# A change to a kernel

A Trainium2 kernel in raw Bass. Each change is traced through the code before it is run; then its result is given, and at the end why.

## The inputs

From the reference program:

~~~python
kernel_name = 'mk_seq_preln_d1_jaxref_r4_848234'
_drawn_inputs = setup_inputs
def setup_inputs(seed: int=0):
    np.random.seed(seed)
    _w = jnp.asarray
    def _L0_attn_setup():
        import jax, jax.numpy as jnp
        import numpy as np
        N_EMBD = 256
        N_HEAD = 16
        HEAD_DIM = N_EMBD // N_HEAD
        LATENT_DIM = N_EMBD // 2
        B, T = (4, 512)
        key = jax.random.key(seed)
        ks = jax.random.split(key, 5)
        def init(k, fan_in, fan_out):
            bound = 1.0 / np.sqrt(fan_in)
            return jax.random.uniform(k, (fan_in, fan_out), jnp.float32, -bound, bound)
        return {'x': jax.random.normal(ks[0], (B, T, N_EMBD), jnp.float32), 'Wc_down': init(ks[1], N_EMBD, LATENT_DIM), 'Wq_up': init(ks[2], LATENT_DIM, N_EMBD), 'Wkv_up': init(ks[3], LATENT_DIM, 2 * HEAD_DIM), 'Wc_proj': init(ks[4], N_EMBD, N_EMBD)}
    _L0_attn_in = _L0_attn_setup()
    def _L0_ffn_setup():
        import jax, jax.numpy as jnp
        import numpy as np
        B, S, N_EMBD = (4, 1024, 256)
        HIDDEN = 4 * N_EMBD
        M_BITS_FC = 3
        M_BITS_PROJ = 3
        BLOCK_K = 32
        def block_quant(v, m_bits, bk):
            *lead, K = v.shape
            vb = v.reshape(*lead, K // bk, bk)
            amax = jnp.max(jnp.abs(vb), axis=-1, keepdims=True)
            tiny = jnp.asarray(2.0 ** (-126), v.dtype)
            e = jnp.floor(jnp.log2(jnp.maximum(amax, tiny)))
            scale = jnp.exp2(e - m_bits)
            q = jnp.round(vb / scale) * scale
            q = vb + jax.lax.stop_gradient(q - vb)
            return q.reshape(v.shape)
        def lowprec_linear(x, w, b, m_bits, bk):
            xq = block_quant(x, m_bits, bk)
            wq = block_quant(w, m_bits, bk)
            return jnp.einsum('bsk,nk->bsn', xq, wq) + b
        key = jax.random.key(seed)
        k0, k1, k2 = jax.random.split(key, 3)
        x = jax.random.normal(k0, (B, S, N_EMBD), jnp.float32)
        w_fc = jax.random.normal(k1, (HIDDEN, N_EMBD), jnp.float32) * (1.0 / np.sqrt(N_EMBD))
        b_fc = jnp.zeros((HIDDEN,), jnp.float32)
        w_proj = jax.random.normal(k2, (N_EMBD, HIDDEN), jnp.float32) * (1.0 / np.sqrt(HIDDEN))
        b_proj = jnp.zeros((N_EMBD,), jnp.float32)
        return {'x': x, 'w_fc': w_fc, 'b_fc': b_fc, 'w_proj': w_proj, 'b_proj': b_proj}
    _L0_ffn_in = _L0_ffn_setup()
    _d = {'L0_attn_x': _L0_attn_in['x'], 'L0_attn_Wc_down': _L0_attn_in['Wc_down'], 'L0_attn_Wq_up': _L0_attn_in['Wq_up'], 'L0_attn_Wkv_up': _L0_attn_in['Wkv_up'], 'L0_attn_Wc_proj': _L0_attn_in['Wc_proj'], 'L0_ffn_w_fc': _L0_ffn_in['w_fc'], 'L0_ffn_b_fc': _L0_ffn_in['b_fc'], 'L0_ffn_w_proj': _L0_ffn_in['w_proj'], 'L0_ffn_b_proj': _L0_ffn_in['b_proj']}
    _x0 = _d['L0_attn_x']
    _d['L0_attn_x'] = jax.random.normal(jax.random.fold_in(jax.random.key(seed), 1), (8, 1024, 256), dtype=_x0.dtype)
    del _x0
    return _d
def setup_inputs(seed=0):
    import zlib
    import numpy as np
    out = dict(_drawn_inputs(seed))
    spreads = {'L0_ffn_b_fc': (0.0, 0.1), 'L0_ffn_b_proj': (0.0, 0.1)}
    factors = {}
    for name, (base, spread) in spreads.items():
        noise = np.random.default_rng([zlib.crc32(name.encode()), seed]).standard_normal(out[name].shape)
        drawn = base * np.exp(spread * noise) if base else spread * noise
        out[name] = jnp.asarray(drawn.astype(out[name].dtype))
    for name, factor in factors.items():
        out[name] = (out[name] * factor).astype(out[name].dtype)
    return out
~~~

## The kernel

This version passes the check below. Parts that the changes do not touch are left out, as marked.

~~~python
from contextlib import ExitStack
import concourse.bass as bass
from concourse import mybir
F32 = mybir.dt.float32
BF16 = mybir.dt.bfloat16
I32 = mybir.dt.int32
ALU = mybir.AluOpType
ACT = mybir.ActivationFunctionType
AX = mybir.AxisListType
P = 128
B, T, C = 8, 1024, 256
H, D = 16, 16
F = 1024
NT = T // P
CHUNK = 512
NCH = T // CHUNK
KC = C // P
KF = F // P
BLK = 32
MBITS = 3
GROUP = 4
NG = H // GROUP
SCALE = 1.0 / float(D) ** 0.5
EPS = 1e-5
SAFE_SCORE = 80.0
SAFE_PRODUCT = 0.95 * SAFE_SCORE / (D * SCALE)
PAIRS = [(0, 0), (0, 1), (1, 0), (0, 2), (1, 1), (2, 0)]
# ... lines 28 to 33 stand in the diff
P_SLOTS = 5
FREE = 1
LAG = 3
def attention_tiles():
    tiles, units = [], []
    for g in range(NG):
        for c in range(NCH):
            for kb in range((c + 1) * CHUNK // P):
                q0 = max(kb * P, c * CHUNK)
# ... lines 43 to 47 left out
                units.append(dict(g=g, c=c, kb=kb, first=kb == 0, last=kb == (c + 1) * CHUNK // P - 1,
                                  tiles=[n for n, t in enumerate(tiles) if t["unit"] == len(units)]))
    return tiles, units
TILES, UNITS = attention_tiles()
NTILE, NUNIT = len(TILES), len(UNITS)
DIAGS = [n for n, t in enumerate(TILES) if t["diag"]]
NYACC = NG * NCH
PV_AT = [u["tiles"][-1] + LAG for u in UNITS]
# ... lines 56 to 73 stand in the diff
def at(table, slot):
    return [k for k, v in table.items() if v == slot]
def wait(eng, sem, value):
    if isinstance(value, int) and value <= 0:
        return
    eng.wait_ge(sem, value)
def hold(eng, sem, tick, value):
    wait(eng, sem, value)
    eng.sem_inc(tick, 1)
def block_kernel(nc, x, wc_down, wq_up, wkv_up, wc_proj, w_fc, b_fc, w_proj, b_proj, out):
    ctx = ExitStack()
    with ctx:
        def sb(name, shape, dt):
            return ctx.enter_context(nc.sbuf_tensor(name, shape, dt))
        def psum(name, shape, dt=F32):
            return ctx.enter_context(nc.psum_tensor(name, shape, dt))
        def sem(name):
            return ctx.enter_context(nc.semaphore(name))
        ident_f = sb("ident_f", [P, P], F32)
# ... lines 93 to 99 stand in the diff
        wq = sb("wq", [P, H * D], F32)
        wkv = sb("wkv", [P, 2 * D], F32)
        wc = sb("wc", [P, KC, C], F32)
        w_fc_t = sb("w_fc_t", [P, KC, F], BF16)
        w_proj_t = sb("w_proj_t", [P, KF, C], BF16)
        xa = sb("xa", [P, NT, C], F32)
        stats = sb("stats", [P, NT, 6], F32)
        mv = sb("mv", [P, NT, 2], F32)
        rstd = sb("rstd", [P, NT], F32)
        xn_t = sb("xn_t", [P, KC, CHUNK], F32)
        lat_t = sb("lat_t", [P, CHUNK], F32)
        qs = sb("qs", [P, KC, 3, T], BF16)
        q_rest = sb("q_rest", [P, KC, CHUNK], F32)
        ks = sb("ks", [D, 3, T], BF16)
# ... lines 114 to 129 stand in the diff
        rstd2 = sb("rstd2", [P, NT], F32)
        xn2 = sb("xn2", [P, NT, C], F32)
        xq = sb("xq", [P, NT, C], BF16)
        xq_t = sb("xq_t", [P, KC, T], BF16)
        x_exp = sb("x_exp", [P, 2, T // BLK], F32)
        h = sb("h", [P, NT, F], F32)
        hq = sb("hq", [P, 2, F], BF16)
# ... lines 137 to 145 left out
        pj = psum("pj", [P, CHUNK])
        fd = psum("fd", [P, CHUNK])
        fd_b = fd[:, :].bitcast(BF16)
        score_b = [score[:, s, :].bitcast(BF16) for s in range(2)]
        w_in = sem("w_in"); ffw_in = sem("ffw_in"); bias_in = sem("bias_in"); bias3_in = sem("bias3_in")
        pool_const = sem("pool_const"); const_ready = sem("const_ready"); ones_ready = sem("ones_ready")
# ... lines 152 to 162 stand in the diff
        ffn1_mm = sem("ffn1_mm"); gelu_done = sem("gelu_done"); hq_done = sem("hq_done"); out_done = sem("out_done")
        rm_mm = sem("rm_mm"); rm_read = sem("rm_read"); rm_max = sem("rm_max"); rm_split = sem("rm_split")
        rm_tr = sem("rm_tr"); rm_rows = sem("rm_rows"); rm_in = sem("rm_in")
# ... lines 166 to 182 stand in the diff
            return exps.unsqueeze(2).broadcast_to([P, exps.shape[1], BLK])
        def p_view(t, slot):
            n = len(t["heads"])
            return probs[:, slot, 0:n * t["step"]].rearrange("p (n w) -> p n w", n=n)[:, :, 0:t["w"]]
# ... lines 187 to 190 left out
        def run(eng, step):
# ... lines 192 to 196 left out
            step(B, False, False, True)
        @block.sync
        def _(sp):
            sp.sem_inc(out_done, FREE)
            sp.dma_start(xa[:, :, :], x_v[0]).then_inc(x_in, 16)
            sp.dma_start(wd[:, :, :], wc_down.rearrange("(k p) n -> p k n", p=P)).then_inc(w_in, 16)
# ... lines 203 to 239 stand in the diff
                    flag = sp.value_load(safe[0:1, 0:1], min_val=0, max_val=1)
                    with sp.If(flag > 0):
                        sp.sem_inc(rm_in, RM_IN)
# ... lines 243 to 280 stand in the diff
            gp = nc.gpsimd
            gp.memset(ident_f[:, :], 0.0).then_inc(pool_const, 1)
            gp.memset(ident_b[:, :], 0.0).then_inc(pool_const, 1)
            gp.memset(future[:, :], 0.0).then_inc(pool_const, 1)
            gp.memset(ones3[:, :], 0.0).then_inc(pool_const, 1)
            gp.memset(neg_half[:, :], -0.5)
# ... lines 287 to 289 left out
            gp.memset(bias3[:, :], 0.0).then_inc(pool_const, 1)
# ... lines 291 to 296 left out
            gp.memset(ones3[0:3, :], 1.0).then_inc(const_ready, 1)
            def mask(b, n):
                t = TILES[n]
                hold(pool, exp_done, pool_tick, b * NTILE + n + 1)
                v = p_view(t, n % P_SLOTS)[:, :, 0:P]
                gp.affine_select(out=v, in_=v, compare_op=ALU.is_ge, fill=0.0, base=0,
                                 pattern=[[0, len(t["heads"])], [1, P]], channel_multiplier=-1).then_inc(mask_done, 1)
            def inverse_deviation(mv_, rstd_, mv_sem, rstd_sem, c):
                hold(pool, mv_sem, pool_tick, c * NT + NT)
# ... lines 306 to 355 stand in the diff
            run(pool, step)
        @block.scalar
        def _(act):
            def exp_tile(b, n, slot):
                t = TILES[n]
                wait(act, s_mm, b * NTILE + n + 1)
                before = n - P_SLOTS
                unit = TILES[before]["unit"] - NUNIT * (before < 0)
                wait(act, pv_done, b * NUNIT + unit + 1)
                nc.scalar.activation(p_view(t, n % P_SLOTS), score_view(t, slot), ACT.Exp, scale=SCALE).then_inc(exp_done, 1)
            def gelu_tile(a, j, slot):
# ... lines 367 to 373 stand in the diff
                        exp_tile(b, n, pos % 2)
                    else:
                        gelu_tile(b - 1, n, pos % 2)
            run(act, step)
        @block.vector
        def _(dve):
            v = nc.vector
            def exponents(exps, src, done, count):
                v.tensor_reduce(exps, src, AX.X, ALU.max, apply_absolute_value=True).then_inc(done, 1)
                wait(dve, done, count + 1)
                bits = exps.bitcast(I32)
                v.tensor_scalar(bits, bits, EXP_MASK, HALF_BIT, op0=ALU.bitwise_and, op1=ALU.bitwise_or).then_inc(done, 1)
                wait(dve, done, count + 2)
                v.scalar_tensor_tensor(src, bcast(exps), ROUND, src, op0=ALU.mult, op1=ALU.add).then_inc(done, 1)
            def quantise(dst, exps, src, done, count):
                exponents(exps, src, done, count)
                wait(dve, done, count + 3)
                v.scalar_tensor_tensor(dst, bcast(exps), -ROUND, src, op0=ALU.mult, op1=ALU.add).then_inc(done, 1)
            def blocks(ap):
                return ap.rearrange("p (n k) -> p n k", k=BLK)
# ... lines 394 to 413 stand in the diff
                        unit = b * NRM + qb * H + hh
                        dve.wait_ge(rm_max, unit + FREE)
                        dve.wait_ge(rm_mm, unit + 1)
                        if qb:
# ... lines 418 to 426 left out
                v.tensor_tensor(nm_rest[:, :, :], neg_max[:, :, :], nm_parts[:, :, 0, :], op=ALU.subtract).then_inc(rm_split, 1)
# ... lines 428 to 430 left out
                v.tensor_tensor(nm_rest[:, :, :], nm_rest[:, :, :], nm_parts[:, :, 1, :], op=ALU.subtract).then_inc(rm_split, 1)
# ... lines 432 to 434 left out
                v.tensor_copy(nm_t[:, :], score_b[1][0:3 * H, 0:T]).then_inc(rm_rows, 1)
            def no_row_maxima(b):
                dve.sem_inc(rm_read, NRM)
# ... lines 438 to 447 stand in the diff
                if kind == "T":
                    v.tensor_copy(xn_t[:, piece[2], :], pj[:, :]).then_inc(pj_read, 1)
                elif kind == "LAT":
# ... lines 451 to 466 stand in the diff
                                  pj[:, 0:4 * D].rearrange("p (j d) -> p j d", d=D)).then_inc(pj_read, 1)
                else:
                    v.tensor_reduce(bound[0:1, 0:2], pj[0:1, 0:2 * P].rearrange("a (n p) -> a n p", n=2), AX.X,
                                    ALU.max).then_inc(pj_read, 1)
                    wait(dve, pj_read, c * N_PROJECT + N_PROJECT)
                    v.tensor_tensor(bound[0:1, 2:3], bound[0:1, 0:1], bound[0:1, 1:2], op=ALU.mult).then_inc(flag_done, 1)
                    wait(dve, flag_done, 3 * c + 1)
                    v.tensor_scalar(bound[0:1, 3:4], bound[0:1, 2:3], SAFE_PRODUCT, None, op0=ALU.is_le).then_inc(flag_done, 1)
                    wait(dve, flag_done, 3 * c + 2)
                    v.tensor_copy(safe[0:1, 0:1], bound[0:1, 3:4]).then_inc(flag_done, 1)
            def feed_piece(a, piece):
                wait(dve, fd_mm, a * N_FEED + FEED.index(piece) + 1)
                kind, n = piece
# ... lines 480 to 497 left out
            def quantise_x(a, u):
                wait(dve, xn2_done, a * NT + 4 * u + 4)
                half = slice(4 * u, 4 * u + 4)
                quantise(blocks(xq[:, half, :].rearrange("p j c -> p (j c)")), x_exp[:, u, :],
                         blocks(xn2[:, half, :].rearrange("p j c -> p (j c)")), xq_done, a * 8 + 4 * u)
            def quantise_h(a, j):
                wait(dve, gelu_done, a * NT + j + 1)
                if j >= 2:
                    wait(dve, fd_mm, a * N_FEED + FEED.index(("HT", j - 2)) + 1)
                quantise(blocks(hq[:, j % 2, :]), h_exp[:, j % 2, :], blocks(h[:, j, :]), hq_done, (a * NT + j) * 4 + FREE)
            def copy_y(b, n):
# ... lines 509 to 520 stand in the diff
                    v.bn_stats(stats[:, j, :], xa[:, j, :]).then_inc(ln1_stats, 1)
                if i == NT // 2 - 1:
                    hold(dve, ln1_stats, dve_tick, c * NT + NT)
# ... lines 524 to 533 stand in the diff
                    wait(dve, s_mm, b * NTILE)
                    v.tensor_copy(k_rows[0:MAXROW, :], k_next[:, :]).then_inc(k_ready, 1)
                    hold(dve, flag_done, dve_tick, 3 * b + 3)
# ... lines 537 to 541 left out
                for s in range(NTILE):
                    if attend and s == LAG:
                        wait(dve, pv_done, b * NUNIT)
                        wait(dve, pj_read, (b + 1) * N_PROJECT)
                        v.tensor_copy(v_ones[:, :, 0:D], v_next[:, :, :]).then_inc(v_ready, 1)
                    if project:
                        for piece in at(PROJECT_AT, s):
# ... lines 549 to 559 stand in the diff
                            quantise_h(b - 1, QUANT_H_AT.index(s))
                    for n, u in enumerate(UNITS):
                        if attend and u["last"] and PV_AT[n] == s:
                            copy_y(b, n)
                        if feed and u["last"] and PV_AT[n] - NTILE == s:
                            copy_y(b - 1, n)
                    for m in range(KC):
                        if attend and RECIP_AT[m] == s:
                            reciprocals(b, m)
                        if feed and RECIP_AT[m] - NTILE == s:
                            reciprocals(b - 1, m)
            run(dve, step)
        @block.tensor
# ... lines 573 to 597 stand in the diff
                    with pe.Fori(0, H) as hh:
                        pe.wait_ge(rm_read, b * NRM + qb * H + hh + FREE)
                        nk = qb * P + P
                        for k0 in range(0, nk, CHUNK):
                            k1 = min(nk, k0 + CHUNK)
                            last = mm(score[:, 0, k0:k1], q_rows[0:MAXROW, hh, qb * P:qb * P + P],
                                      k_rows[0:MAXROW, k0:k1], start=True, stop=True)
                        last.then_inc(rm_mm, 1)
                hold(pe, rm_split, pe_tick, 5 * b + 5)
                for qb in range(NT):
                    last = transpose(score_b[1][0:3 * H, qb * P:qb * P + P],
                                     nm_parts[:, qb, :, :].rearrange("p s h -> p (s h)"), ident_b[:, :])
                last.then_inc(rm_tr, 1)
                wait(pe, rm_rows, b + 1)
# ... lines 612 to 625 stand in the diff
                if kind == "S":
                    wait(pe, exp_done, b * NTILE + n + 1)
                else:
                    wait(pe, gelu_done, b * NT - NT + n + 1)
            def products(b, n):
                u = UNITS[n]
                e = u["g"] * NCH + u["c"]
                wait(pe, exp_done, b * NTILE + u["tiles"][-1] + 1)
                masks = sum(d <= u["tiles"][-1] for d in DIAGS)
                if TILES[u["tiles"][-1]]["diag"]:
# ... lines 636 to 640 left out
                for i in u["tiles"]:
                    t = TILES[i]
                    q = t["q0"] - t["c"] * CHUNK
                    for k, j in enumerate(t["heads"]):
                        last = mm(yacc[32 * j:32 * j + 32, e % 2, q:q + t["w"]], v_ones[:, u["kb"], :],
                                  p_view(t, i % P_SLOTS)[:, k, :], start=u["first"], stop=u["last"])
                last.then_inc(pv_done, 1)
            def project_piece(c, piece):
                idx = c * N_PROJECT + PROJECT.index(piece)
                wait(pe, pj_read, idx)
                kind = piece[0]
                if kind == "T":
                    _, u, k = piece
                    wait(pe, xn_done, c * NT + 4 * u + 4)
                    for i in range(4):
                        last = transpose(pj[:, i * P:i * P + P], xa[:, 4 * u + i, k * P:k * P + P], ident_f[:, :])
                elif kind == "LAT":
                    for k in range(KC):
                        last = mm(pj[:, :], wd[:, k, :], xn_t[:, k, :], start=k == 0, stop=k == KC - 1)
                elif kind == "Q":
                    last = mm(pj[:, :], wq[:, piece[2] * P:piece[2] * P + P], lat_t[:, :], start=True, stop=True)
                elif kind == "K":
                    last = mm(pj[0:D, :], wkv[:, 0:D], lat_t[:, :], start=True, stop=True)
                elif kind == "V":
                    for i in range(4):
                        last = mm(pj[:, i * D:i * D + D], lat_t[:, i * P:i * P + P], wkv[:, D:2 * D], start=True, stop=True)
# ... lines 667 to 671 left out
            def feed_piece(a, piece):
# ... lines 673 to 681 left out
                elif kind == "XT":
                    wait(pe, xq_done, a * 8 + 4 * n + 4)
                    for k in range(KC):
                        for i in range(4):
                            last = transpose(fd_b[:, k * CHUNK + i * P:k * CHUNK + i * P + P],
                                             xq[:, 4 * n + i, k * P:k * P + P], ident_b[:, :])
                elif kind == "HT":
                    wait(pe, hq_done, (a * NT + n) * 4 + 4 + FREE)
                    for k in range(KF):
                        last = transpose(fd_b[:, k * P:k * P + P], hq[:, n % 2, k * P:k * P + P], ident_b[:, :])
                else:
                    mm(fd[:, 0:C], ones3[:, :], bias3[:, F:F + C], start=True, stop=False)
                    for k in range(KF):
                        last = mm(fd[:, 0:C], hq_t[:, n % 2, k, :], w_proj_t[:, k, :], start=False, stop=k == KF - 1)
                last.then_inc(fd_mm, 1)
            def hidden(b, j, slot, user):
# ... lines 698 to 700 left out
                for half in range(2):
                    o = score[:, slot, half * CHUNK:(half + 1) * CHUNK]
                    cols = slice(half * CHUNK, (half + 1) * CHUNK)
                    mm(o, ones3[:, :], bias3[:, cols], start=True, stop=False)
                    for k in range(KC):
                        last = mm(o, xq_t[:, k, j * P:j * P + P], w_fc_t[:, k, cols], start=False, stop=k == KC - 1)
                last.then_inc(ffn1_mm, 1)
            def step(b, project, attend, feed):
# ... lines 709 to 717 left out
                users = [("S", NTILE - 2 - NTILE), ("S", NTILE - 1 - NTILE)] + order
                pos = {x: i for i, x in enumerate(order)}
                for s in range(NTILE):
                    if attend:
                        i = pos["S", s]
                        scores(b, s, i % 2, users[i])
# ... lines 724 to 729 stand in the diff
                        if s == FFN1_AT:
                            for j in range(NT):
                                i = pos["G", j]
                                hidden(b, j, i % 2, users[i])
                    for n in range(NUNIT):
                        if attend and PV_AT[n] == s:
# ... lines 736 to 756 left out
~~~

## The check

Each version is built for the chip and then run in the instruction-level simulator with its race detector on. The run must end, and the outputs must be finite and agree with the reference within bounds. A version can fail by a data race, a semaphore race, a deadlock, NaN or inf, wrong values, a read of memory that it has not written, or a refusal by the build. The simulator fills memory that was never written with NaN and refuses most reads of bytes that still belong to an earlier tile. The race detector takes semaphore waits and drains, with what follows from them, as order. Queue order serves between TensorE's matmuls and transposes, except in the row-tile case below; on another engine it does not order a compute instruction's write after an earlier compute instruction's read, whatever the distance. It also counts as data races, when nothing orders them, two engines on one PSUM bank and 32-partition quadrant, reads included; two matmuls from different row tiles of one tiling mode into one bank and quadrant; and two Pool instructions in which different Q7 cores both read or both write the same 16 partitions, the cores being counted from each operand's start partition. A wait on an engine's compute instruction covers its earlier compute instructions. Most reads of SBUF or PSUM bytes last written under another tensor's name are refused, padding included.

## Change 1, to the kernel above

~~~diff
--- before.py
+++ after.py
@@ -28,6 +28,7 @@
 NP_ = len(PAIRS)
 MAXROW = NP_ * D
 KROWS = MAXROW + 3
+PART3 = 2 * D
 EXP_MASK = 0x7F800000
 HALF_BIT = 0x00400000
 ROUND = float(2 ** (23 - MBITS))
@@ -56,18 +57,22 @@
 Y_AT = [PV_AT[n] for n, u in enumerate(UNITS) if u["last"]]
 PROJECT = [("T", 0, 0), ("T", 0, 1), ("LAT", 0), ("Q", 0, 0), ("Q", 0, 1), ("K", 0), ("V", 0),
            ("T", 1, 0), ("T", 1, 1), ("LAT", 1), ("Q", 1, 0), ("Q", 1, 1), ("K", 1), ("V", 1), ("FLAG",)]
-PROJECT_AT = dict(zip(PROJECT, [14, 15, 17, 19, 20, 23, 24, 31, 33, 36, 39, 42, 45, 48, 58]))
+PROJECT_AT = dict(zip(PROJECT, [12, 13, 15, 18, 20, 22, 24, 31, 33, 36, 39, 42, 45, 48, 53]))
 FEED = [("PROJ", t) for t in range(NT // 2)] + [("XT", u) for u in range(2)]
 FEED += [x for j in range(NT) for x in (("HT", j), ("F2", j))]
-FEED_AT = dict(zip(FEED, [8, 9, 10, 11, 21, 22] + [x for j in range(NT) for x in (30 + 6 * j, 33 + 6 * j)]))
-FFN1_AT = 25
-QUANT_X_AT = [18, 19]
-QUANT_H_AT = [27 + 6 * j for j in range(NT)]
+FEED_AT = dict(zip(FEED, [15, 16, 17, 18, 25, 26] + [x for j in range(NT) for x in (34 + 6 * j, 37 + 6 * j)]))
+FFN1_AT = 28
+QUANT_X_AT = [22, 23]
+QUANT_H_AT = [29 + 6 * j for j in range(NT)]
 LN1_AT = [4, 5, 6, 7]
-NORM1_AT = [8, 9, 10, 11]
-NORM2_AT = [13, 14, 15, 16]
-RECIP_AT = [Y_AT[3] + 3, Y_AT[7] + 3]
-AMAX_AT = 53
+RSTD1_AT, NORM1_AT = 8, [10, 11]
+AMAX_AT = 50
+RSTD2_AT, NORM2_AT = 19, [20, 21]
+RECIP_AT = [Y_AT[3] + 5, Y_AT[7] + 5]
+SCALE_AT = [Y_AT[3] + 11, Y_AT[7] + 11]
+WEIGHT_QUANT_AT = [9, 12]
+WEIGHTS = [(w, i) for w in ("fc", "proj") for i in range(2)]
+WEIGHTS_AT = dict(zip(WEIGHTS, [18, 21, 24, 27]))
 N_PROJECT, N_FEED = len(PROJECT), len(FEED)
 def ring(attend, feed):
     return [x for n in range(NTILE) for x in [("S", n)] * attend + [("G", j) for j in range(NT) if n == FFN1_AT] * feed]
@@ -93,7 +98,7 @@
         ident_b = sb("ident_b", [P, P], BF16)
         future = sb("future", [P, P], F32)
         neg_half = sb("neg_half", [P, NT], F32)
-        zero_rows = sb("zero_rows", [3, T], BF16)
+        zero_rows = sb("zero_rows", [D, T], BF16)
         ones3 = sb("ones3", [P, P], BF16)
         bias3 = sb("bias3", [P, F + C], BF16)
         wd = sb("wd", [P, KC, P], F32)
@@ -114,16 +119,19 @@
         k_rest = sb("k_rest", [D, CHUNK], F32)
         k_next = sb("k_next", [MAXROW, T], BF16)
         v_next = sb("v_next", [P, NT, D], F32)
+        amax_q = sb("amax_q", [P, KC * NCH], F32)
+        amax_k = sb("amax_k", [D, NCH], F32)
         amax = sb("amax", [P, 2], F32)
         bound = sb("bound", [1, 4], F32)
         safe = sb("safe", [1, 1], I32)
-        q_rows = sb("q_rows", [KROWS, H, T], BF16)
+        q_rows = sb("q_rows", [MAXROW + D, H, T], BF16)
         k_rows = sb("k_rows", [KROWS, T], BF16)
         v_ones = sb("v_ones", [P, NT, 2 * D], F32)
         probs = sb("probs", [P, P_SLOTS, 2 * CHUNK], F32)
         y_raw = sb("y_raw", [P, 2, T], F32)
         y_t = sb("y_t", [P, KC, T], F32)
         den = sb("den", [P, KC, T], F32)
+        den_dense = sb("den_dense", [P, KC, 8 * T // P], F32)
         x1 = sb("x1", [P, NT, C], F32)
         stats2 = sb("stats2", [P, NT, 6], F32)
         mv2 = sb("mv2", [P, NT, 2], F32)
@@ -152,11 +160,12 @@
         wquant = sem("wquant"); w_tr = sem("w_tr"); w_ready = sem("w_ready"); bias_split = sem("bias_split")
         x_in = sem("x_in"); ln1_stats = sem("ln1_stats"); ln1_mv = sem("ln1_mv"); ln1_rstd = sem("ln1_rstd")
         xn_done = sem("xn_done"); pj_mm = sem("pj_mm"); pj_read = sem("pj_read"); q_hi = sem("q_hi"); q_lo = sem("q_lo")
-        k_hi = sem("k_hi"); k_lo = sem("k_lo"); k_in = sem("k_in"); q_in = [sem(f"q_in{g}") for g in range(NG)]
-        amax_done = sem("amax_done"); flag_done = sem("flag_done")
+        k_hi = sem("k_hi"); k_lo = sem("k_lo"); k_in = sem("k_in"); q_out = sem("q_out"); q_in = [sem(f"q_in{m}") for m in range(KC)]; zeros_out = sem("zeros_out")
+        amax_parts = sem("amax_parts"); amax_done = sem("amax_done"); flag_done = sem("flag_done")
         k_ready = sem("k_ready"); v_ready = sem("v_ready")
         s_mm = sem("s_mm"); exp_done = sem("exp_done"); mask_done = sem("mask_done"); pv_done = sem("pv_done")
-        y_read = sem("y_read"); y_in = [sem(f"y_in{i}") for i in range(2)]
+        y_read = sem("y_read"); y_out = [sem(f"y_out{i}") for i in range(2)]; y_in = sem("y_in")
+        den_in = sem("den_in"); rden_out = sem("rden_out")
         recip_done = sem("recip_done"); yn_done = sem("yn_done")
         x1_in = sem("x1_in"); fd_mm = sem("fd_mm"); fd_read = sem("fd_read"); ln2_stats = sem("ln2_stats")
         ln2_mv = sem("ln2_mv"); ln2_rstd = sem("ln2_rstd"); xn2_done = sem("xn2_done"); xq_done = sem("xq_done")
@@ -166,17 +175,19 @@
         pool_tick = sem("pool_tick"); dve_tick = sem("dve_tick"); sp_tick = sem("sp_tick"); pe_tick = sem("pe_tick")
         NRM = NT * H
         RM_IN = 3 * H * 16
-        Q_IN = (NP_ * GROUP + 1) * 16
+        Q_IN = NP_ * 16
         K_IN = NP_ * 16
-        Y_IN = 2 * GROUP * 16
         x_v = x.rearrange("b (j p) c -> b p j c", p=P)
         out_v = out.rearrange("b (j p) c -> b p j c", p=P)
+        q_dram = nc.dram_tensor("q_dram", (H, PART3, 3, T), BF16, kind="Internal").ap()
+        y_dram = nc.dram_tensor("y_dram", (H, 2 * D, T), F32, kind="Internal").ap()
+        rden_dram = nc.dram_tensor("rden_dram", (H, T), F32, kind="Internal").ap()
         w_fc_raw = h[:, 0:2, :].rearrange("p a (t k) -> p (a t) k", k=C)
         w_proj_raw = h[:, 2:4, :]
-        w_fc_q = probs[:, 0, :].bitcast(BF16)
-        w_proj_q = probs[:, 1, :].bitcast(BF16)
-        bias_row = y_t[0:1, :, :].rearrange("p k t -> p (k t)")[:, 0:F + C]
-        bias_parts = den[0:1, :, :].rearrange("p k t -> p (k t)").bitcast(BF16)[:, 0:3 * (F + C)].rearrange(
+        w_fc_q = xq[:, :, :].rearrange("p j c -> p (j c)")
+        w_proj_q = hq[:, :, :].rearrange("p a f -> p (a f)")
+        bias_row = xn2[0:1, :, :].rearrange("p k t -> p (k t)")[:, 0:F + C]
+        bias_parts = x1[0:1, :, :].rearrange("p k t -> p (k t)").bitcast(BF16)[:, 0:3 * (F + C)].rearrange(
             "p (s n) -> p s n", s=3)
         w_exp = [x_exp[:, :, :].rearrange("p a n -> p (a n)"), h_exp[:, :, :].rearrange("p a n -> p (a n)")]
         def bcast(exps):
@@ -203,37 +214,51 @@
             sp.dma_start(wq[:, :], wq_up).then_inc(w_in, 16)
             sp.dma_start(wkv[:, :], wkv_up).then_inc(w_in, 16)
             sp.dma_start(wc[:, :, :], wc_proj.rearrange("(k p) n -> p k n", p=P)).then_inc(w_in, 16)
+            sp.dma_start(bias_row[0:1, 0:F], b_fc.rearrange("(a n) -> a n", a=1)).then_inc(bias_in, 16)
+            sp.dma_start(bias_row[0:1, F:F + C], b_proj.rearrange("(a n) -> a n", a=1)).then_inc(bias_in, 16)
             sp.dma_start(w_fc_raw, w_fc.rearrange("(t p) k -> p t k", p=P)).then_inc(ffw_in, 16)
             sp.dma_start(w_proj_raw, w_proj.rearrange("(t p) k -> p t k", p=P)).then_inc(ffw_in, 16)
-            sp.dma_start(bias_row[0:1, 0:F], b_fc.rearrange("(a n) -> a n", a=1)).then_inc(bias_in, 16)
-            sp.dma_start(bias_row[0:1, F:F + C], b_proj.rearrange("(a n) -> a n", a=1)).then_inc(bias_in, 16)
-            sp.wait_ge(bias_split, 5)
             sp.wait_ge(const_ready, 1)
-            for s in range(3):
-                sp.dma_start(bias3[s:s + 1, :], bias_parts[0:1, s, :]).then_inc(bias3_in, 16)
-            def spread_queries(c, g):
-                m = g * GROUP // 8
-                hold(sp, q_lo, sp_tick, c * 8 + 2 * (2 + m) + 2)
-                wait(sp, s_mm, c * NTILE - NTILE + (g + 1) * NTILE // NG)
+            sp.dma_start(q_dram[:, D:PART3, 2, :].rearrange("h d t -> d h t"),
+                         zero_rows[:, :].unsqueeze(1).broadcast_to([D, H, T])).then_inc(zeros_out, 16)
+            def heads(m):
+                return slice(8 * m, 8 * m + 8)
+            def store_queries(c, m):
+                hold(sp, q_lo, sp_tick, c * 4 + 2 + m + 1)
+                wait(sp, q_in[m], c * Q_IN)
+                sp.dma_start(q_dram[heads(m), 0:D, :, :].rearrange("h d a t -> h d (a t)"),
+                             qs[:, m, :, :].rearrange("p a t -> p (a t)")).then_inc(q_out, 16)
+            def spread_queries(c, m):
+                hold(sp, q_out, sp_tick, c * 32 + 16 * m + 16)
+                wait(sp, s_mm, c * NTILE - NTILE + (m + 1) * NTILE // KC)
                 for i, (a, _) in enumerate(PAIRS):
-                    for hh in range(g * GROUP, (g + 1) * GROUP):
-                        r = hh % 8 * D
-                        sp.dma_start(q_rows[i * D:(i + 1) * D, hh, :], qs[r:r + D, m, a, :]).then_inc(q_in[g], 16)
-                sp.dma_start(q_rows[MAXROW:KROWS, g * GROUP:(g + 1) * GROUP, :],
-                             zero_rows[:, :].unsqueeze(1).broadcast_to([3, GROUP, T])).then_inc(q_in[g], 16)
+                    rows = PART3 if a == 2 else D
+                    sp.dma_start(q_rows[i * D:i * D + rows, heads(m), :],
+                                 q_dram[heads(m), 0:rows, a, :].rearrange("h d t -> d h t")).then_inc(q_in[m], 16)
             def spread_keys(c):
-                wait(sp, k_lo, c * 4 + 4)
+                wait(sp, k_lo, c * 2 + 2)
                 wait(sp, k_ready, c)
                 for i, (_, a) in enumerate(PAIRS):
                     sp.dma_start(k_next[i * D:(i + 1) * D, :], ks[:, a, :]).then_inc(k_in, 16)
-            def gather_y(b, g):
+            def store_y(b, g):
+                if g % 2 == 0:
+                    hold(sp, y_in, sp_tick, (2 * b + g // 2 - 1) * 32)
                 wait(sp, y_read, b * NYACC + 2 * g + 2)
-                if g == 0:
+                sp.dma_start(y_dram[g * GROUP:(g + 1) * GROUP].rearrange("h d t -> (h d) t"),
+                             y_raw[:, g % 2, :]).then_inc(y_out[g % 2], 16)
+            def gather_y(b, m):
+                for i in range(2):
+                    hold(sp, y_out[i], sp_tick, (2 * b + m + 1) * 16)
+                wait(sp, rden_out, (2 * b + m) * 16)
+                sp.dma_start(den_dense[:, m, :], y_dram[heads(m), D, :].rearrange("h (c n) -> h c n", c=P // 8)).then_inc(den_in, 16)
+                if m == 0:
                     wait(sp, fd_mm, b * N_FEED - N_FEED + NT // 2)
-                for j in range(GROUP):
-                    r, m = (g * GROUP + j) % 8 * D, (g * GROUP + j) // 8
-                    for dst, r0 in ((y_t, 32 * j), (den, 32 * j + D)):
-                        sp.dma_start(dst[r:r + D, m, :], y_raw[r0:r0 + D, g % 2, :]).then_inc(y_in[g % 2], 16)
+                sp.dma_start(y_t[:, m, :], y_dram[heads(m), 0:D, :]).then_inc(y_in, 16)
+                wait(sp, recip_done, 2 * b + m + 1)
+                sp.dma_start(rden_dram[heads(m), :].rearrange("h (c n) -> (h c) n", c=P // 8),
+                             den_dense[:, m, :]).then_inc(rden_out, 16)
+                wait(sp, rden_out, (2 * b + m + 1) * 16)
+                sp.dma_start(den[:, m, :], rden_dram[heads(m), :].unsqueeze(1).broadcast_to([8, D, T])).then_inc(y_in, 16)
             def step(b, project, attend, feed):
                 if attend:
                     hold(sp, flag_done, sp_tick, 3 * b + 3)
@@ -243,38 +268,47 @@
                 if project and attend:
                     wait(sp, pj_mm, b * N_PROJECT + PROJECT.index(("T", 1, 1)) + 1)
                     sp.dma_start(xa[:, :, :], x_v[b + 1]).then_inc(x_in, 16)
-                if feed:
-                    gather_y(b - 1, NG - 1)
                 if attend:
-                    spread_queries(b, NG - 1)
+                    spread_queries(b, 1)
                     with sp.If(flag < 1):
                         row_maxima(b)
                 if feed:
                     wait(sp, out_done, 16 * b - 16 + FREE)
                     sp.dma_start(x1[:, :, :], x_v[b - 1]).then_inc(x1_in, 16)
+                    store_y(b - 1, 3)
+                    gather_y(b - 1, 1)
+                if attend and not feed:
+                    sp.wait_ge(bias_split, 5)
+                    for s in range(3):
+                        sp.dma_start(bias3[s:s + 1, :], bias_parts[0:1, s, :]).then_inc(bias3_in, 16)
                 if attend:
+                    store_y(b, 0)
+                    store_y(b, 1)
                     gather_y(b, 0)
-                    gather_y(b, 1)
                 if project:
+                    store_queries(b + 1, 0)
+                    store_queries(b + 1, 1)
                     spread_keys(b + 1)
                     spread_queries(b + 1, 0)
-                    spread_queries(b + 1, 1)
                 if attend:
-                    gather_y(b, 2)
-                if project:
-                    spread_queries(b + 1, 2)
+                    store_y(b, 2)
                 if feed:
                     wait(sp, fd_read, b * N_FEED + FREE)
                     sp.dma_start(out_v[b - 1], x1[:, :, :]).then_inc(out_done, 16)
             def row_maxima(b):
-                for g in range(NG):
-                    wait(sp, q_in[g], (b + 1) * Q_IN)
+                for m in range(KC):
+                    wait(sp, q_in[m], (b + 1) * Q_IN)
                 wait(sp, rm_rows, b + 1)
                 for s in range(3):
                     for hh in range(H):
                         sp.dma_start(q_rows[MAXROW + s:MAXROW + s + 1, hh, :],
                                      nm_t[s * H + hh:s * H + hh + 1, :]).then_inc(rm_in, 16)
             run(sp, step)
+            sp.wait_ge(zeros_out, 16)
+            sp.wait_ge(q_out, 32 * B)
+            sp.wait_ge(rden_out, 32 * B)
+            for i in range(2):
+                sp.wait_ge(y_out[i], 32 * B)
             sp.wait_ge(out_done, 16 * B + FREE)
         @block.gpsimd
         def _(pool):
@@ -306,50 +340,35 @@
                 gp.tensor_scalar(rstd_[:, :], mv_[:, :, 1], EPS, None, op0=ALU.add).then_inc(rstd_sem, 1)
                 hold(pool, rstd_sem, pool_tick, 2 * c + 1)
                 gp.tensor_tensor(rstd_[:, :], rstd_[:, :], neg_half[:, :], op=ALU.pow).then_inc(rstd_sem, 1)
-            def normalise(dst, src, mv_, rstd_, rstd_sem, done, c, tiles):
-                hold(pool, rstd_sem, pool_tick, 2 * c + 2)
-                for j in tiles:
-                    gp.tensor_scalar(dst[:, j, :], src[:, j, :], mv_[:, j, 0:1], rstd_[:, j:j + 1],
-                                     op0=ALU.subtract, op1=ALU.mult).then_inc(done, 1)
-            def low_parts(parts, rest, read, read_at, lo, lo_at):
-                hold(pool, read, pool_tick, read_at)
-                gp.tensor_copy(parts[1], rest).then_inc(lo, 1)
-                hold(pool, lo, pool_tick, lo_at + 1)
+            def third_part(parts, rest, hi, hi_at, lo):
+                hold(pool, hi, pool_tick, hi_at)
                 gp.tensor_tensor(parts[2], rest, parts[1], op=ALU.subtract).then_inc(lo, 1)
             def project_piece(c, piece):
-                done = c * N_PROJECT + PROJECT.index(piece) + 1
                 if piece[0] == "Q":
                     _, u, m = piece
                     cols = slice(u * CHUNK, (u + 1) * CHUNK)
-                    low_parts([qs[:, m, i, cols] for i in range(3)], q_rest[:, m, :], pj_read, done,
-                              q_lo, c * 8 + 2 * (2 * u + m))
+                    third_part([qs[:, m, i, cols] for i in range(3)], q_rest[:, m, :], q_hi, c * 8 + 2 * (2 * u + m) + 2, q_lo)
                 elif piece[0] == "K":
                     u = piece[1]
                     cols = slice(u * CHUNK, (u + 1) * CHUNK)
-                    low_parts([ks[:, i, cols] for i in range(3)], k_rest[:, :], pj_read, done, k_lo, c * 4 + 2 * u)
+                    third_part([ks[:, i, cols] for i in range(3)], k_rest[:, :], k_hi, c * 4 + 2 * u + 2, k_lo)
             def scale_outputs(b, m):
-                hold(pool, recip_done, pool_tick, 2 * b + m + 1)
+                hold(pool, y_in, pool_tick, (2 * b + m + 1) * 32)
                 gp.tensor_tensor(y_t[:, m, :], y_t[:, m, :], den[:, m, :], op=ALU.mult).then_inc(yn_done, 1)
             def step(b, project, attend, feed):
                 for s in range(NTILE):
                     if project:
-                        if s == NORM1_AT[0]:
+                        if s == RSTD1_AT:
                             inverse_deviation(mv, rstd, ln1_mv, ln1_rstd, b + 1)
-                        if s in NORM1_AT:
-                            i = NORM1_AT.index(s)
-                            normalise(xa, xa, mv, rstd, ln1_rstd, xn_done, b + 1, [2 * i, 2 * i + 1])
                         for piece in at(PROJECT_AT, s):
                             project_piece(b + 1, piece)
                     if feed:
-                        if s == NORM2_AT[0]:
+                        if s == RSTD2_AT:
                             inverse_deviation(mv2, rstd2, ln2_mv, ln2_rstd, b - 1)
-                        if s in NORM2_AT:
-                            i = NORM2_AT.index(s)
-                            normalise(xn2, x1, mv2, rstd2, ln2_rstd, xn2_done, b - 1, [2 * i, 2 * i + 1])
                     for m in range(KC):
-                        if attend and RECIP_AT[m] == s:
+                        if attend and SCALE_AT[m] == s:
                             scale_outputs(b, m)
-                        if feed and RECIP_AT[m] - NTILE == s:
+                        if feed and SCALE_AT[m] - NTILE == s:
                             scale_outputs(b - 1, m)
                     if attend and TILES[s]["diag"]:
                         mask(b, s)
@@ -367,7 +386,6 @@
                 wait(act, ffn1_mm, a * NT + j + 1)
                 wait(act, hq_done, a * 4 * NT + FREE)
                 nc.scalar.activation(h[:, j, :], score[:, slot, :], ACT.Gelu).then_inc(gelu_done, 1)
-            act.wait_ge(w_ready, 2)
             def step(b, project, attend, feed):
                 for pos, (kind, n) in enumerate(ring(attend, feed)):
                     if kind == "S":
@@ -394,20 +412,23 @@
             for free in (fd_read, hq_done, rm_read, rm_max):
                 dve.sem_inc(free, FREE)
             v.memset(k_rows[MAXROW:KROWS, :], 1.0).then_inc(ones_ready, 1)
-            dve.wait_ge(ffw_in, 32)
-            quantise(blocks(w_fc_q), w_exp[0], blocks(h[:, 0:2, :].rearrange("p a k -> p (a k)")), wquant, 0)
-            quantise(blocks(w_proj_q), w_exp[1], blocks(h[:, 2:4, :].rearrange("p a k -> p (a k)")), wquant, 4)
-            dve.wait_ge(bias_in, 32)
-            for i in range(3):
-                v.tensor_copy(bias_parts[0:1, i, :], bias_row[0:1, :]).then_inc(bias_split, 1)
-                dve.wait_ge(bias_split, 2 * i + 1)
-                if i < 2:
-                    v.tensor_tensor(bias_row[0:1, :], bias_row[0:1, :], bias_parts[0:1, i, :], op=ALU.subtract).then_inc(bias_split, 1)
-                    dve.wait_ge(bias_split, 2 * i + 2)
-            dve.wait_ge(w_tr, 1)
-            v.tensor_copy(w_fc_t[:, :, :].rearrange("p k n -> p (k n)"), score_b[0]).then_inc(w_ready, 1)
-            dve.wait_ge(w_tr, 2)
-            v.tensor_copy(w_proj_t[:, :, :].rearrange("p k n -> p (k n)"), score_b[1]).then_inc(w_ready, 1)
+            def split_biases():
+                dve.wait_ge(bias_in, 32)
+                for i in range(3):
+                    v.tensor_copy(bias_parts[0:1, i, :], bias_row).then_inc(bias_split, 1)
+                    dve.wait_ge(bias_split, 2 * i + 1)
+                    if i < 2:
+                        v.tensor_tensor(bias_row, bias_row, bias_parts[0:1, i, :], op=ALU.subtract).then_inc(bias_split, 1)
+                        dve.wait_ge(bias_split, 2 * i + 2)
+            def quantise_weights(i):
+                dve.wait_ge(ffw_in, 32)
+                raw = blocks(h[:, 2 * i:2 * i + 2, :].rearrange("p a k -> p (a k)"))
+                quantise(blocks((w_fc_q, w_proj_q)[i]), w_exp[i], raw, wquant, 4 * i)
+            def weight_piece(piece):
+                w, i = piece
+                dve.wait_ge(w_tr, WEIGHTS.index(piece) + 1)
+                dst = (w_fc_t if w == "fc" else w_proj_t)[:, :, :].rearrange("p k n -> p (k n)")
+                v.tensor_copy(dst[:, i * 1024:(i + 1) * 1024], fd_b).then_inc(w_ready, 1)
             def row_maxima(b):
                 for qb in range(NT):
                     with dve.Fori(0, H) as hh:
@@ -438,10 +459,13 @@
                 dve.sem_inc(rm_max, NRM)
                 dve.sem_inc(rm_split, 5)
                 dve.sem_inc(rm_rows, 1)
-            def first_parts(parts, rest, src, hi, hi_at):
-                v.tensor_copy(parts, src).then_inc(hi, 1)
+            def first_parts(parts, rest, src, hi, hi_at, read_at, largest_):
+                v.tensor_copy(parts[0], src).then_inc(hi, 1)
                 wait(dve, hi, hi_at + 1)
-                v.tensor_tensor(rest, src, parts, op=ALU.subtract).then_inc(pj_read, 1)
+                v.tensor_tensor(rest, src, parts[0], op=ALU.subtract).then_inc(pj_read, 1)
+                wait(dve, pj_read, read_at)
+                v.tensor_copy(parts[1], rest).then_inc(hi, 1)
+                v.tensor_reduce(largest_, parts[0], AX.X, ALU.max, apply_absolute_value=True).then_inc(amax_parts, 1)
             def project_piece(c, piece):
                 wait(dve, pj_mm, c * N_PROJECT + PROJECT.index(piece) + 1)
                 kind = piece[0]
@@ -451,16 +475,19 @@
                     v.tensor_copy(lat_t[:, :], pj[:, :]).then_inc(pj_read, 1)
                 elif kind == "Q":
                     _, u, m = piece
-                    for g in (2 * m, 2 * m + 1):
-                        wait(dve, q_in[g], c * Q_IN)
                     n = 2 * u + m
-                    wait(dve, q_lo, c * 8 + 2 * n - 2)
-                    first_parts(qs[:, m, 0, u * CHUNK:(u + 1) * CHUNK], q_rest[:, m, :], pj[:, :], q_hi, c * 4 + n)
+                    wait(dve, q_out, c * 32)
+                    wait(dve, q_lo, c * 4 + n - 1)
+                    cols = slice(u * CHUNK, (u + 1) * CHUNK)
+                    first_parts([qs[:, m, i, cols] for i in range(2)], q_rest[:, m, :], pj[:, :], q_hi, c * 8 + 2 * n,
+                                c * N_PROJECT + PROJECT.index(piece) + 1, amax_q[:, n:n + 1])
                 elif kind == "K":
                     u = piece[1]
                     wait(dve, k_in, c * K_IN)
-                    wait(dve, k_lo, c * 4 + 2 * u)
-                    first_parts(ks[:, 0, u * CHUNK:(u + 1) * CHUNK], k_rest[:, :], pj[0:D, :], k_hi, c * 2 + u)
+                    wait(dve, k_lo, c * 2 + u)
+                    cols = slice(u * CHUNK, (u + 1) * CHUNK)
+                    first_parts([ks[:, i, cols] for i in range(2)], k_rest[:, :], pj[0:D, :], k_hi, c * 4 + 2 * u,
+                                c * N_PROJECT + PROJECT.index(piece) + 1, amax_k[:, u:u + 1])
                 elif kind == "V":
                     u = piece[1]
                     v.tensor_copy(v_next[:, 4 * u:4 * u + 4, :],
@@ -509,12 +536,16 @@
                 u = UNITS[n]
                 e = u["g"] * NCH + u["c"]
                 wait(dve, pv_done, b * NUNIT + n + 1)
-                wait(dve, y_in[u["g"] % 2], (2 * b + u["g"] // 2) * Y_IN)
+                wait(dve, y_out[u["g"] % 2], (2 * b + u["g"] // 2) * 16)
                 v.tensor_copy(y_raw[:, u["g"] % 2, u["c"] * CHUNK:(u["c"] + 1) * CHUNK], yacc[:, e % 2, :]).then_inc(y_read, 1)
             def reciprocals(b, m):
-                for i in range(2):
-                    wait(dve, y_in[i], (2 * b + m + 1) * Y_IN)
-                v.reciprocal(den[:, m, :], den[:, m, :]).then_inc(recip_done, 1)
+                wait(dve, den_in, (2 * b + m + 1) * 16)
+                v.reciprocal(den_dense[:, m, :], den_dense[:, m, :]).then_inc(recip_done, 1)
+            def normalise(dst, src, mv_, rstd_, rstd_sem, done, c, half):
+                hold(dve, rstd_sem, dve_tick, 2 * c + 2)
+                for j in range(4 * half, 4 * half + 4):
+                    v.tensor_scalar(dst[:, j, :], src[:, j, :], mv_[:, j, 0:1], rstd_[:, j:j + 1],
+                                    op0=ALU.subtract, op1=ALU.mult).then_inc(done, 1)
             def statistics(c, i):
                 wait(dve, x_in, c * 16 + 16)
                 for j in (2 * i, 2 * i + 1):
@@ -524,10 +555,9 @@
                     for j in range(NT):
                         v.bn_aggr(mv[:, j, :], stats[:, j, :]).then_inc(ln1_mv, 1)
             def largest(c):
-                wait(dve, q_hi, c * 4 + 4)
-                wait(dve, k_hi, c * 2 + 2)
-                v.tensor_reduce(amax[:, 0:1], qs[:, :, 0, :], AX.XY, ALU.max, apply_absolute_value=True).then_inc(amax_done, 1)
-                v.tensor_reduce(amax[0:D, 1:2], ks[:, 0, :], AX.X, ALU.max, apply_absolute_value=True).then_inc(amax_done, 1)
+                wait(dve, amax_parts, (c + 1) * 6)
+                v.tensor_reduce(amax[:, 0:1], amax_q[:, :], AX.X, ALU.max).then_inc(amax_done, 1)
+                v.tensor_reduce(amax[0:D, 1:2], amax_k[:, :], AX.X, ALU.max).then_inc(amax_done, 1)
             def step(b, project, attend, feed):
                 if attend:
                     wait(dve, k_in, (b + 1) * K_IN)
@@ -549,11 +579,22 @@
                             project_piece(b + 1, piece)
                         if s in LN1_AT:
                             statistics(b + 1, LN1_AT.index(s))
+                        if s in NORM1_AT:
+                            normalise(xa, xa, mv, rstd, ln1_rstd, xn_done, b + 1, NORM1_AT.index(s))
                         if s == AMAX_AT:
                             largest(b + 1)
+                    if attend and not feed:
+                        if s == 0:
+                            split_biases()
+                        if s in WEIGHT_QUANT_AT:
+                            quantise_weights(WEIGHT_QUANT_AT.index(s))
+                        for piece in at(WEIGHTS_AT, s):
+                            weight_piece(piece)
                     if feed:
                         for piece in at(FEED_AT, s):
                             feed_piece(b - 1, piece)
+                        if s in NORM2_AT:
+                            normalise(xn2, x1, mv2, rstd2, ln2_rstd, xn2_done, b - 1, NORM2_AT.index(s))
                         if s in QUANT_X_AT:
                             quantise_x(b - 1, QUANT_X_AT.index(s))
                         if s in QUANT_H_AT:
@@ -573,25 +614,25 @@
         def _(pe):
             mm, transpose = nc.tensor.matmul, nc.tensor.transpose
             pe.wait_ge(const_ready, 1)
-            pe.wait_ge(wquant, 4)
-            for k in range(KC):
-                for t in range(KF):
-                    last = transpose(score_b[0][:, k * F + t * P:k * F + t * P + P],
-                                     w_fc_q[:, t * C + k * P:t * C + k * P + P], ident_b[:, :])
-            last.then_inc(w_tr, 1)
-            pe.wait_ge(wquant, 8)
-            for k in range(KF):
-                for t in range(KC):
-                    last = transpose(score_b[1][:, k * C + t * P:k * C + t * P + P],
-                                     w_proj_q[:, t * F + k * P:t * F + k * P + P], ident_b[:, :])
-            last.then_inc(w_tr, 1)
-            pe.wait_ge(w_ready, 2)
             pe.wait_ge(ones_ready, 1)
             pe.wait_ge(w_in, 64)
-            pe.wait_ge(bias3_in, 48)
+            def weight_piece(piece):
+                w, i = piece
+                n = WEIGHTS.index(piece)
+                wait(pe, wquant, 4 if w == "fc" else 8)
+                wait(pe, w_ready, n)
+                if w == "fc":
+                    for t in range(KF):
+                        last = transpose(fd_b[:, t * P:t * P + P], w_fc_q[:, t * C + i * P:t * C + i * P + P], ident_b[:, :])
+                else:
+                    for k in range(4):
+                        for t in range(KC):
+                            at_ = t * F + (4 * i + k) * P
+                            last = transpose(fd_b[:, k * C + t * P:k * C + t * P + P], w_proj_q[:, at_:at_ + P], ident_b[:, :])
+                last.then_inc(w_tr, 1)
             def row_maxima(b):
-                for g in range(NG):
-                    wait(pe, q_in[g], (b + 1) * Q_IN)
+                for m in range(KC):
+                    wait(pe, q_in[m], (b + 1) * Q_IN)
                 wait(pe, k_ready, b + 1)
                 hold(pe, exp_done, pe_tick, b * NTILE)
                 for qb in range(NT):
@@ -612,14 +653,14 @@
             def scores(b, n, slot, user):
                 t = TILES[n]
                 slot_free(b, user)
-                if n % (NTILE // NG) == 0:
-                    wait(pe, q_in[t["g"]], (b + 1) * Q_IN)
+                if n % (NTILE // KC) == 0:
+                    wait(pe, q_in[t["g"] // 2], (b + 1) * Q_IN)
                 if n == 0:
                     wait(pe, k_ready, b + 1)
                     wait(pe, rm_in, (b + 1) * RM_IN)
                 for i, j in enumerate(t["heads"]):
                     last = mm(score[:, slot, i * t["step"]:i * t["step"] + t["w"]], k_rows[:, t["kb"] * P:t["kb"] * P + P],
-                              q_rows[:, t["g"] * GROUP + j, t["q0"]:t["q0"] + t["w"]], start=True, stop=True)
+                              q_rows[0:KROWS, t["g"] * GROUP + j, t["q0"]:t["q0"] + t["w"]], start=True, stop=True)
                 last.then_inc(s_mm, 1)
             def slot_free(b, user):
                 kind, n = user
@@ -724,6 +765,12 @@
                     if project:
                         for piece in at(PROJECT_AT, s):
                             project_piece(b + 1, piece)
+                    if attend and not feed:
+                        for piece in at(WEIGHTS_AT, s):
+                            weight_piece(piece)
+                        if s == NTILE - 1:
+                            pe.wait_ge(bias3_in, 48)
+                            pe.wait_ge(w_ready, len(WEIGHTS))
                     if feed:
                         for piece in at(FEED_AT, s):
                             feed_piece(b - 1, piece)
~~~

### Trace

1. Inventory, in the diff's order.
- Constants: `PART3 = 32`; schedule tables move; `RSTD1_AT`, `RSTD2_AT`, `SCALE_AT`, `WEIGHTS` are new.
- Buffers: `zero_rows` grows to 16 rows, `q_rows` to 112 rows; `amax_q`, `amax_k`, `den_dense` are new.
- Semaphores: `q_out`, `q_in[m]`, `zeros_out`, `amax_parts`, `y_out[i]`, `y_in`, `den_in`, `rden_out`.
- DRAM scratch `q_dram`, `y_dram`, `rden_dram`; weight staging moves to `xq` and `hq`, bias staging to `xn2` and `x1`.
- SP: query, y and denominator traffic goes through DRAM; the zero rows are written once.
- Pool loses normalise and the middle part; DVE gains both and partial maxima, and its weight work moves into step 0; ACT loses its `w_ready` wait.
- PE: weight transposes go to `fd_b` in step 0; scores use `q_rows[0:KROWS]`.

2. Shapes of the query rows. `PAIRS` entry 5 is (2, 0), so its DMA fills rows 80 to 111 from `q_dram[heads, 0:32, 2, :]`; the other five fill 16 rows each. Rows 96 to 98 are therefore the zeros taken from `q_dram[:, 16:32, 2, :]`. `Q_IN = 96` matches six DMAs per m. PE takes rows 0 to 98 on both operands. Sound.

3. Query split counts. DVE raises `q_hi` twice per Q piece, giving 8 per c, and Pool holds at `c * 8 + 2n + 2`. Pool raises `q_lo` once, 4 per c. `q_rest[:, m]` is reused at n and n-2; `q_lo >= c * 4 + n - 1` covers piece n-2 (n = 2: value 1, piece 0 done). Store m = 0 needs pieces 0 and 2, wait value 3; store m = 1 needs 4. The K counts follow with 4 per c for `k_hi` and 2 for `k_lo`. Closed.

4. Partial maxima. `amax_parts` gets six increments per c, four Q and two K, and `largest` waits `(c + 1) * 6`. Could DVE overwrite `amax_q` in c+1 while `largest(c)` still reads it? The FLAG piece on DVE waits `pj_mm`, whose PE work needs `amax`, so the read is complete before the next c's pieces, provided the unprinted FLAG lines wait `amax_done`.

5. Normalisation on DVE. `bn_stats` reads `xa`, then `hold(dve, ln1_stats, ...)`, then `ln1_mv`, Pool's power, and `hold(dve, rstd_sem, dve_tick, 2 * c + 2)` before the in-place write. Each link is a wait. The reads by PE wait `xn_done >= c * NT + 4u + 4`, matching four increments per half.

6. Bias and weight staging. SP loads `bias_row` inside `xn2`; `split_biases` waits `bias_in` 32 and raises `bias_split` five times. `bias3` rows are copied from `x1` in step 0. Could the x1 load of step 1 overwrite them during that read? In step 1, SP first waits `pj_mm >= 15 + 9` before the `xa` load; PE reaches those products after `pe.wait_ge(bias3_in, 48)` at the end of step 0. That path closes it. Weight pieces: fd_b is 1024 bf16, one bank; piece n waits `w_ready >= n`, and DVE waits `w_tr >= n + 1`. Gelu's write of `h` follows `ffn1_mm`, after PE's `w_ready` wait.

7. y and denominators. `store_y(b, 0)` and `store_y(b, 1)` may be in flight together, but they use `y_out[0]` and `y_out[1]`; `gather_y` waits 16 more on each. For b = 0, m = 0 that is 16 and 16. `rden_out` is waited before and after each use, so only one DMA is in flight on it. `y_in` has two DMAs, always waited in multiples of 32, and the next pair starts after `store_y` with even g holds the previous total. Closed. Each `y_raw` reuse waits `y_out`.

8. The same question for `q_out`. In the project step SP runs
`store_queries(b + 1, 0)`, `store_queries(b + 1, 1)`, `spread_keys(b + 1)`, `spread_queries(b + 1, 0)`.
With c = 0: store 0 waits `q_lo >= 3`, then `q_in[0]` at 0, and issues a DMA adding 16 to `q_out`. Store 1 waits `q_lo >= 4` and `q_in[1]`, and issues another DMA adding 16 to the same `q_out`. Nothing between waits for `q_out`. `spread_keys` waits `k_lo >= 2` and issues `k_in` DMAs. Then `hold(sp, q_out, sp_tick, 16)` runs with both stores possibly in flight.

9. What can bring `q_out` to 16? Store 0 alone, store 1 alone, or a mixture such as 9 + 7. The Trainium skill on DMA engines says exactly this: two DMAs in flight on one semaphore let a later one's early completions fill the earlier one's count, and completion is not FIFO per issuing engine. Is there another order from store 0 to the hold? `q_in[1]` and `k_lo` concern other work, so none exists. For c = 4 the threshold is 144 with a base of 128: the same ambiguity. For m = 1 the threshold is c * 32 + 32, the whole total, which is unambiguous. So the m = 0 wait can be met by different increments, and the spread can read `q_dram[0:8]` before it is written.

10. The zeros. SP issues the write of `q_dram[:, D:PART3, 2, :]` with `zeros_out`. The first reader is the a == 2 DMA of `spread_queries(0, 0)`, whose waits are `q_out` and `s_mm` only. `zeros_out` is waited once, after `run(sp, step)`. The `q_out` stores write only d from 0 to 15, and their completion does not show that all the zeros have landed: by the Trainium skill, completion is not FIFO per issuing engine. This is an unordered write and read of DRAM, a second fault, met after the hold of step 8.

11. Remaining WAR edges on `q_dram`: store c waits `q_in[m] >= c * Q_IN`, closing the previous spread's reads. DVE's `qs` rewrite waits `q_out >= c * 32`, a full total. Both are fine.

12. Weighing. Two orders rest on queue order between DMAs. The `q_out` hold at 16 with 32 arriving comes first in the program and holds on each c; the zero-row read follows it directly. The forecast is a semaphore race at that hold, with a data race on `q_dram` as the near alternative; the remaining chance of a pass is that the detector credits DMAs of one queue with order.

Verdict before the run: it fails with a semaphore race (chance of passing: 24 in 100).

### Result

The version failed with a semaphore race.

~~~text
SemaphoreRace: SP (I-78) waits for semaphore $123 q_out >= 16, which can be met by SP (I-66) (incremented it to 16) and also by SP (I-69) (incremented it to 32): on hardware the wait may pass after either.
~~~

## Trying a fix

Steps 8 and 9: I-66 and I-69 are the two `store_queries` DMAs, and `q_out >= 16` is the m = 0 hold. Only the pair's total, `c * 32 + 32`, is unambiguous. Step 10's `zeros_out` also lacks a completion wait before the zeros are read, and SP has no `bias3_in` wait of its own before the `x1` load.

~~~diff
--- before.py
+++ after.py
@@ -230,5 +230,5 @@
                              qs[:, m, :, :].rearrange("p a t -> p (a t)")).then_inc(q_out, 16)
             def spread_queries(c, m):
-                hold(sp, q_out, sp_tick, c * 32 + 16 * m + 16)
+                hold(sp, q_out, sp_tick, c * 32 + 32)
                 wait(sp, s_mm, c * NTILE - NTILE + (m + 1) * NTILE // KC)
                 for i, (a, _) in enumerate(PAIRS):
@@ -275,4 +275,5 @@
                 if feed:
                     wait(sp, out_done, 16 * b - 16 + FREE)
+                    sp.wait_ge(bias3_in, 48)
                     sp.dma_start(x1[:, :, :], x_v[b - 1]).then_inc(x1_in, 16)
                     store_y(b - 1, 3)
@@ -304,6 +305,6 @@
                         sp.dma_start(q_rows[MAXROW + s:MAXROW + s + 1, hh, :],
                                      nm_t[s * H + hh:s * H + hh + 1, :]).then_inc(rm_in, 16)
+            sp.wait_ge(zeros_out, 16)
             run(sp, step)
-            sp.wait_ge(zeros_out, 16)
             sp.wait_ge(q_out, 32 * B)
             sp.wait_ge(rden_out, 32 * B)
~~~

Both stores are issued before either spread of the same c, so 32 per c is reachable and needs both. The zero write ends before the first spread. The `x1` load waits for `bias3_in` at 48, because PE's own wait follows its last `s_mm` increment and SP could pass first. No wait has a producer behind it, so deadlock is unlikely. The risk is a further race in the DRAM traffic for y, or in left-out lines. Chance of passing: 77 in 100.

The patched version passed the check.

The pass confirms that asking for the pair's total removes the ambiguity in `q_out`. It proves neither the `zeros_out` nor the `bias3_in` wait alone, and the patched version was not run on a chip. The patch cures the fault and keeps the DRAM route. It gives up an overlap: the m = 0 spread now also waits for the m = 1 store, and all of SP's steps wait for the zeros. No further place needs mending in the printed lines.

## Why change 1 failed

The deciding rule is the message's own, and the Trainium skill's DMA page supports it: with two DMAs in flight on one semaphore, a wait below their joint total names neither. Before the change the spread read `qs` directly, behind Pool's `q_lo` count, so no DMA had to land first. A chip could be harmed: `spread_queries` could read `q_dram` rows not yet landed (not run).

The trace in hindsight. Steps 8 and 9 decided it. Step 6 is false: "PE reaches those products after `pe.wait_ge(bias3_in, 48)`". `pj_mm` 24 is piece T(1, 1) of c = 1, issued at slot 33 of step 0, before that wait, so the cited path does not order the `x1` load. The patched version gives SP its own `bias3_in` wait.

Step 7 is false: "`store_y` with even g holds the previous total". `store_y(b, 2)` holds 2b * 32, while the total after `gather_y(b, 0)` is (2b + 1) * 32. Step 4 rested on left-out lines.

The result settles that one queue's order does not excuse the shared count. Step 10's missing wait stands in the code, unreported by the message; the patched version moves the `zeros_out` wait ahead of `run(sp, step)`.

To carry over. When two DMAs that may be in flight together raise one semaphore, check every wait below their joint total: 16 of a possible 32 does not name the first DMA.
